# A change to a kernel

A Trainium2 kernel in Tile. Each change is traced through the code before it is run; then its result is given, and at the end why.

## The inputs

From the reference program:

~~~python
kernel_name = 'mk_gnn_resnorm_d2_gnn_r8_6a76eb'
~~~

The reference program's inputs, by name, type and shape:

~~~text
x: float32 [6250, 128]
src: int32 [100000]
dst: int32 [100000]
edge_attr_64: float32 [100000, 64]
L0_gnn_W_edge: float32 [64, 128]
L0_gnn_W_ne: float32 [256, 128]
L0_gnn_b_ne: float32 [128]
L0_gnn_W_self: float32 [128, 128]
L0_gnn_b_self: float32 [128]
L1_gnn_w_l: float32 [128, 128]
L1_gnn_b_l: float32 [128]
L1_gnn_w_r: float32 [128, 128]
L1_gnn_b_r: float32 [128]
L1_gnn_att: float32 [4, 32]
L1_gnn_bias: float32 [128]
L1_gnn_ln_w: float32 [128]
L1_gnn_ln_b: float32 [128]
~~~

## The kernel

This version passes the check below. Parts that the changes do not touch are left out, as marked.

~~~python
import itertools
from contextlib import ExitStack
import concourse.bass as bass
import concourse.tile as tile
from concourse import mybir
from concourse.masks import make_identity
from concourse._compat import with_exitstack
F32 = mybir.dt.float32
F32R = mybir.dt.float32r
I32 = mybir.dt.int32
AF = mybir.ActivationFunctionType
OP = mybir.AluOpType
AX = mybir.AxisListType
SP = mybir.EngineType.SP
P = 128
N = 6250
E = 100000
D = 128
DE = 64
H, C = 4, 32
SLOPE = 0.2
EPS = 1e-5
NB = -(-N // P)
NP = NB * P
TAIL = N - (NB - 1) * P
BG = 7
NG = NB // BG
G = 4
CH = 16
T = 784
NR = NP + P
HW = C + 1
BIG = 1e30
W = 96
GN = T // G
S = G * P
LAG = 2
def least(g):
    return N * (max(g - LAG, 0) / GN) ** 2
FINAL = [next((c for c in range(GN - 1) if least(c + 1) - 1 >= (b + 1) * P), GN - 1) for b in range(NB)]
TV = -(-E // P)
NOWHERE = 1e6
RAW = 12
MACROS = (12,) * 15 + (9, 7)
AHEAD = 4
BUFS = 30
MG = max(MACROS)
HV = C + 2
CR, CC = 125, 800
TR = 112
LAST = E - (P - 1) * T
K0 = G
K1 = 3 * G
RA, RB = 2, 4
W0 = D + 1
WX = D
WM = WX + H
W1 = WM + H * HW
@with_exitstack
def gnn_resnorm(
    ctx: ExitStack,
    tc: tile.TileContext,
    x, src, dst, ea, w_edge, w_ne, b_ne, w_self, b_self,
    w_l, b_l, w_r, b_r, att, bias, ln_w, ln_b, out,
):
    nc = tc.nc
    PSUM = bass.MemoryType.PSUM
    const = ctx.enter_context(tc.tile_pool(name="const", bufs=1))
    dram = ctx.enter_context(tc.tile_pool(name="dram", bufs=1, space=bass.MemoryType.DRAM))
    xw_t = dram.tile([NP, D], F32, name="xw_t")
    xl_t = dram.tile([NP, D], F32, name="xl_t")
    def blocks(t, c0, c1, g):
        return t[g * BG * P:(g + 1) * BG * P, c0:c1].rearrange("(b p) d -> p b d", p=P)
    const_t = {}
    def keep(name, *shape, dtype=F32):
        const_t[name] = const.tile(list(shape), dtype, name=name)
        return const_t[name]
# ... lines 78 to 84 left out
    dpad = dram.tile([1, E + 2 * S], F32, name="dpad")
    src_i = keep("src_i", P, T, dtype=I32)
    dl = keep("dl", P, T)
    nb = keep("nb", P, GN)
    sel = keep("sel", P, GN)
    iota_w, iota_p = keep("iota_w", P, W), keep("iota_p", P, 1)
    lself = keep("lself", P, NB, H)
    x1 = keep("x1", P, NB, D)
    xl = keep("xl", P, NB, D)
    stat = keep("stat", P, NB, nc.vector.BN_AGGR_DIM)
    ring = keep("ring", P, BUFS, G, D)
    def over(t, n):
        return t.unsqueeze(1).to_broadcast([t.shape[0], n, t.shape[1]])
    def spread(t, n):
        return t.unsqueeze(2).to_broadcast([t.shape[0], t.shape[1], n])
    def moments(pool, y):
        n = y.shape[1]
        st = pool.tile([P, n, nc.vector.BN_STATS_DIM], F32, name=f"ln_st{n}")
        mv = pool.tile([P, n, nc.vector.BN_AGGR_DIM], F32, name=f"ln_mv{n}")
        for b in range(n):
            nc.vector.bn_stats(st[:, b, :], y[:, b, :])
            nc.vector.bn_aggr(mv[:, b, :], st[:, b, :])
        rs = pool.tile([P, n], F32, name=f"ln_rs{n}")
        nc.vector.tensor_scalar(rs, mv[:, :, 1], EPS, None, op0=OP.add)
        nc.scalar.activation(rs, rs, AF.Sqrt)
        return mv, rs
    def normed(pool, y, z, mv, rs, act=False):
        n = y.shape[1]
        nc.vector.reciprocal(rs, rs)
        if act:
            nm = pool.tile([P, n], F32, name=f"ln_nm{n}")
            nc.vector.scalar_tensor_tensor(nm, mv[:, :, 0], -1.0, rs, op0=OP.mult, op1=OP.mult)
            for b in range(n):
                nc.scalar.activation(z[:, b, :], y[:, b, :], AF.Identity, bias=nm[:, b:b + 1], scale=rs[:, b:b + 1])
            return
        for b in range(n):
            nc.vector.tensor_scalar(z[:, b, :], y[:, b, :], mv[:, b, 0:1], rs[:, b:b + 1],
                                    op0=OP.subtract, op1=OP.mult)
    def first_nodes(pool, bank, lag):
        XB = {}
        def load(g):
            xb = XB[g] = pool.tile([P, BG, D], F32, name="xb", bufs=3)
            b0 = g * BG
            if g < NG - 1:
                nc.sync.dma_start(xb, x[b0 * P:(b0 + BG) * P, :].rearrange("(b p) d -> p b d", p=P))
            else:
                nc.vector.memset(xb[:, BG - 1, :], 0.0)
                nc.sync.dma_start(xb[:, 0:BG - 1, :],
                                  x[b0 * P:(NB - 1) * P, :].rearrange("(b p) d -> p b d", p=P))
                nc.sync.dma_start(xb[0:TAIL, BG - 1, :], x[(NB - 1) * P:, :])
        load(0)
        yield
        load(1)
        yield
        load(2)
        banks, turned, xw = {}, {}, {}
        for b in range(NB + lag):
            yield
            if b < NB:
                g, i = divmod(b, BG)
                p = banks[b] = bank()
                nc.tensor.transpose(p[:, 2 * D:3 * D], XB[g][:, i, :], ident)
                xT = turned[b] = pool.tile([P, D], F32, name="nT", bufs=4)
# ... lines 148 to 152 left out
            if i == 0:
                xw[g] = pool.tile([P, BG, D], F32, name="xw", bufs=2)
            p = banks.pop(b)
            nc.tensor.matmul(p[:, 0:2 * D], turned.pop(b), w_xs, start=True, stop=True)
            nc.vector.tensor_add(xw[g][:, i, :], p[:, 0:D], b_xs[:, 0:D])
            nc.vector.tensor_add(x1[:, b, :], p[:, D:2 * D], b_xs[:, D:])
# ... lines 159 to 164 left out
    def first_output(pool, b0, s):
        n = s.shape[1]
        bs = slice(b0, b0 + n)
        rc = pool.tile([P, n], F32, name=f"rc{n}")
        nc.vector.tensor_scalar(rc, s[:, :, D], 1.0, None, op0=OP.max)
        nc.vector.reciprocal(rc, rc)
        y = pool.tile([P, n, D], F32, name=f"y{n}")
        nc.vector.tensor_tensor(y, s[:, :, 0:D], spread(rc, D), op=OP.mult)
        nc.vector.tensor_add(y, y, x1[:, bs, :])
        return y, *moments(pool, y)
    def turn(b, bank):
        nc.tensor.transpose(bank[:, 2 * D:3 * D], x1[:, b, :], ident)
    def times_lr(pool, bank):
        xT = pool.tile([P, D], F32, name="xT")
        nc.scalar.copy(xT, bank[:, 2 * D:3 * D])
        nc.tensor.matmul(bank[:, 0:2 * D], xT, w_lr, start=True, stop=True)
    def second_input(pool, banks, b0, r):
        n = r.shape[1]
        bs = slice(b0, b0 + n)
        for b in range(n):
            nc.vector.tensor_add(xl[:, b0 + b, :], banks[b][:, 0:D], b_lr[:, 0:D])
            nc.vector.tensor_add(r[:, b, 0:D], banks[b][:, D:2 * D], b_lr[:, D:])
        y = pool.tile([P, n, D], F32, name=f"y{n}")
        nc.vector.tensor_add(y, xl[:, bs, :], r[:, :, 0:D])
        nc.vector.scalar_tensor_tensor(y, y, SLOPE, y, op0=OP.mult, op1=OP.max)
        nc.vector.tensor_tensor(y, y, over(att_b, n), op=OP.mult)
        nc.vector.tensor_reduce(lself[:, bs, :], y.rearrange("p b (h c) -> p b h c", h=H), AX.X, OP.add)
    def ready(pool, b0, n, lnw_r=lnw_b):
        bs = slice(b0, b0 + n)
        st = pool.tile([P, n, nc.vector.BN_STATS_DIM], F32, name=f"rd_st{n}")
        for b in range(n):
            nc.vector.bn_stats(st[:, b, :], xl[:, b0 + b, :])
            nc.vector.bn_aggr(stat[:, b0 + b, :], st[:, b, :])
        nc.vector.tensor_tensor(xl[:, bs, :], xl[:, bs, :], over(lnw_r, n), op=OP.mult)
    def gather(to, table, index, t):
        nc.gpsimd.indirect_dma_start(
            out=to, out_offset=None, in_=table[0:min(table.shape[0], NP), :],
            in_offset=bass.IndirectOffsetOnAxis(ap=index[:, t:t + 1], axis=0))
    def tiles_of(g):
        return range(g * G, min((g + 1) * G, TV))
    XG = {}
    slots = itertools.cycle(range(BUFS))
    def gather_group(g, table):
        XG[g] = ring[:, next(slots)]
        if len(tiles_of(g)) < G:
            nc.vector.memset(XG[g], 0.0)
        for t in tiles_of(g):
            gather(XG[g][:, t - g * G, :], table, src_i, t)
    with tc.tile_pool(name="p0", bufs=1) as pool, tc.tile_pool(name="p0p", bufs=1, space=PSUM) as ps, \
            tc.manual_schedule():
        LR = T // TR - 1
        FULL = E // P
        def rows_of(name, ap, pad):
            rows = pool.tile([TR, LR + 1, P], I32, name=name)
            nc.vector.memset(rows[:, LR, :], pad)
            o = LR * TR
            nc.sync.dma_start(rows[:, 0:LR, :], ap[0:o * P].rearrange("(c r p) -> r c p", r=TR, p=P))
            nc.sync.dma_start(rows[0:FULL - o, LR, :], ap[o * P:FULL * P].rearrange("(r p) -> r p", p=P))
            return rows
        def spare_row(rows, ap):
            r = FULL - LR * TR
            nc.sync.dma_start(rows[r:r + 1, LR, 0:E - FULL * P], ap[FULL * P:E].rearrange("(r p) -> r p", r=1))
        def turned(rows, name):
            rf = pool.tile([TR, LR + 1, P], F32, name=name)
            for c in range(LR + 1):
                nc.vector.tensor_copy(rf[:, c, :], rows[:, c, :])
                pt = ps.tile([P, TR], F32, name="pt", bufs=2)
                nc.tensor.transpose(pt, rf[:, c, :], ident[0:TR, 0:TR])
                yield c, pt
        def on_each(t, ap):
            nc.sync.dma_start(t, bass.AP(tensor=ap.tensor, offset=ap.offset, ap=[[0, P], [1, D]]))
        nodes = first_nodes(pool, lambda: ps.tile([P, 4 * D], F32, name="bank", bufs=4), 2)
        make_identity(nc, ident)
        s_rows = rows_of("s_rows", src, 0)
        nc.scalar.dma_start(fst, bass.AP(tensor=dst.tensor, offset=dst.offset, ap=[[S, 1], [S, GN], [1, 1]]))
        nc.scalar.dma_start(w_xs[:, 0:D], w_ne[0:D, :])
        nc.scalar.dma_start(w_xs[:, D:], w_self)
        next(nodes)
        d = pool.tile([CR, CC + 1], I32, name="d")
        nc.vector.memset(d[:, CC:], 2 * N)
        nc.sync.dma_start(d[0:CR - 1], bass.AP(tensor=dst.tensor, offset=dst.offset, ap=[[CC, CR - 1], [1, CC + 1]]))
        nc.vector.memset(ones, 1.0)
        nc.gpsimd.affine_select(out=valid, in_=ones[:, 0:1], pattern=[[0, 1]], compare_op=OP.is_gt, fill=0.0,
                                base=TAIL, channel_multiplier=-1)
        lim = pool.tile([1, GN], F32, name="lim")
        for t, step, base, p in ((lim, GN, -LAG, 0), (iota_w, W, 0, 0), (iota_p, 1, 0, 1)):
            nc.gpsimd.iota(t, pattern=[[1, step]], base=base, channel_multiplier=p, allow_small_or_imprecise_dtypes=True)
        spare_row(s_rows, src)
        for k, v in enumerate((b_ne, b_self)):
            on_each(b_xs[:, k * D:(k + 1) * D], v)
        nc.sync.dma_start(d[CR - 1:CR, 0:CC], dst[E - CC:E].rearrange("(p t) -> p t", p=1))
        next(nodes)
        we2 = pool.tile([P, D], F32, name="we2")
        wn2 = pool.tile([P, D], F32, name="wn2")
        nc.sync.dma_start(we2[0:DE], w_edge)
        nc.sync.dma_start(we2[DE:], w_edge)
        nc.sync.dma_start(wn2, w_ne[D:, :])
        next(nodes)
        d_rows = rows_of("d_rows", dst, int(NOWHERE))
        spare_row(d_rows, dst)
        nc.sync.dma_start(w_lr[:, 0:D], w_l)
        nc.sync.dma_start(w_lr[:, D:], w_r)
        for t, v in ((b_lr[:, 0:D], b_l), (b_lr[:, D:], b_r), (att_b, att), (bias_b, bias), (lnw_b, ln_w), (lnb_b, ln_b)):
            on_each(t, v)
        def sources():
            before = None
            for c, pt in itertools.chain(turned(s_rows, "s_f"), ((None, None),)):
                if before is not None:
                    nc.vector.tensor_copy(src_i[:, before[0] * TR:(before[0] + 1) * TR], before[1])
                    if before[0] == 0:
                        for g in range(RAW):
                            gather_group(g, x)
                before = c, pt
        def w_product():
            pt = ps.tile([P, TR + D], F32, name="one")
            nc.tensor.transpose(pt[:, 0:D], we2, ident)
            weT = pool.tile([P, D], F32, name="weT")
            nc.vector.tensor_copy(weT, pt[:, 0:D])
            pw = ps.tile([P, TR + D], F32, name="one")
            nc.tensor.matmul(pw[:, 0:D], weT, wn2, start=True, stop=True)
            nc.vector.memset(wc, 0.0)
            nc.vector.tensor_copy(wc[0:DE, 0:D], pw[0:DE, 0:D])
            nc.vector.tensor_copy(wc[DE:, D:], pw[DE:, 0:D])
        nbad = pool.tile([CR, 1], F32, name="nbad")
        def unsorted_pairs():
            df = pool.tile([CR, CC], F32, name="df")
            nc.vector.tensor_copy(df, d[:, 0:CC])
            nc.sync.dma_start(dpad[0:1, 1:1 + E].rearrange("o (p t) -> (o p) t", p=CR), df)
            fill = pool.tile([1, 2 * S], F32, name="fill")
            nc.vector.memset(fill, NOWHERE)
            nc.sync.dma_start(dpad[0:1, 0:1], fill[:, 0:1])
            nc.sync.dma_start(dpad[0:1, 1 + E:], fill[:, 1:])
            bad = pool.tile([CR, CC], F32, name="bad")
            nc.vector.tensor_tensor(bad, d[:, 0:CC], d[:, 1:], op=OP.is_gt)
            nc.vector.tensor_reduce(nbad, bad, AX.X, OP.add)
        def bad_windows():
            tot = ps.tile([P, TR + D], F32, name="one")
            nc.tensor.matmul(tot[0:1, 0:1], ones[0:CR, 0:1], nbad, start=True, stop=True)
            nc.vector.memset(fst[:, 0:1], 0)
            nc.vector.tensor_copy(fst_f, fst)
            span = pool.tile([1, 2, GN], F32, name="span")
            nc.vector.memset(span[:, 0, GN - 1:], float(N))
            nc.vector.tensor_copy(span[:, 0, 0:GN - 1], fst_f[:, 1:])
            nc.vector.tensor_sub(span[:, 0, :], span[:, 0, :], fst_f)
            nc.vector.tensor_scalar(span[:, 0, :], span[:, 0, :], float(W), None, op0=OP.is_ge)
            nc.vector.tensor_scalar(lim, lim, 0.0, N ** 0.5 / GN, op0=OP.max, op1=OP.mult)
            nc.vector.tensor_tensor(lim, lim, lim, op=OP.mult)
            nc.vector.tensor_scalar(lim, lim, 0.5, None, op0=OP.subtract)
            nc.vector.tensor_tensor(span[:, 1, :], fst_f, lim, op=OP.is_lt)
            nspan = pool.tile([1, 1], F32, name="nspan")
            nc.vector.tensor_reduce(nspan, span, AX.XY, OP.add)
            nc.vector.tensor_tensor(flag, tot[0:1, 0:1], nspan, op=OP.add)
        def destinations():
            pb = ps.tile([P, TR + D], F32, name="one")
            nc.tensor.matmul(pb[:, 0:GN], ones[0:1, :], fst_f, start=True, stop=True)
            bb = pool.tile([P, GN], F32, name="bb")
            nc.vector.tensor_copy(bb, pb[:, 0:GN])
            nc.vector.tensor_scalar(nb, bb, iota_p, -1.0, op0=OP.add, op1=OP.mult)
            step = pool.tile([P, GN], F32, name="step")
            nc.vector.memset(step, 0.0)
            nc.vector.tensor_sub(step[:, 1:], bb[:, 1:], bb[:, 0:GN - 1])
            nc.vector.tensor_scalar(sel, step, iota_p, None, op0=OP.is_equal)
            for c, pt in turned(d_rows, "d_f"):
                nc.vector.tensor_sub(dl[:, c * TR:(c + 1) * TR].rearrange("p (g k) -> p g k", k=G),
                                     pt.rearrange("p (g k) -> p g k", k=G),
                                     spread(bb[:, c * TR // G:(c + 1) * TR // G], G))
                yield
        def biases():
            nc.vector.tensor_add(b_lr[:, 0:D], b_lr[:, 0:D], bias_b)
            nc.vector.tensor_sub(b_lr[:, D:], b_lr[:, D:], bias_b)
        sources()
        rest = None
        for b, _ in enumerate(nodes):
            if b == 4:
                unsorted_pairs()
            elif b == 8:
                bad_windows()
            elif b == 12:
                w_product()
            elif b == 16:
                rest = destinations()
            elif b == 40:
                biases()
            if rest is not None:
                next(rest, None)
    def near():
        ctx = ExitStack()
        with ctx:
            keep = ctx.enter_context(tc.tile_pool(name="near", bufs=1))
            sum_t = dram.tile([NR, W0], F32, name="sum_t")
            xr_t = dram.tile([NR, D], F32, name="xr_t")
            out_t = dram.tile([NR, H * HV], F32, name="out_t")
            kps = ctx.enter_context(tc.tile_pool(name="nearp", bufs=1, space=PSUM))
            rows_q = kps.tile([P, W + D], F32, name="rows_q")
# ... lines 359 to 361 left out
            zero = keep.tile([P, H * HV], F32, name="zero")
# ... lines 363 to 367 left out
            def onehot(pool, g, dtype):
                a = pool.tile([P, G, W], dtype, name="a")
                nc.vector.tensor_tensor(a, over(iota_q, G), spread(dl[:, g * G:(g + 1) * G], W), op=OP.is_equal)
                return a
            def first_row(g):
                return nc.values_load(fst[0:1, g:g + 1], engines=(SP,), min_val=0, max_val=N - 1,
                                      skip_runtime_bounds_check_because="a destination, from 0 to N - 1")
            with tc.tile_pool(name="e0", bufs=3) as pool, tc.tile_pool(name="e0p", bufs=2, space=PSUM) as ps, \
                    tc.tile_pool(name="e0q", bufs=1, space=PSUM) as ps1, tc.manual_schedule():
                msgs = []
                for i in range(3):
                    m = pool.tile([P, G, 2, W0], F32R, name=f"msg{i}", bufs=1)
                    nc.vector.memset(m[:, :, 0, D:].bitcast(F32), 1.0)
                    nc.vector.memset(m[:, :, 1, D:].bitcast(F32), 0.0)
                    msgs.append(m)
                pt = ps1.tile([P, 2, G // 2, P], F32, name="pt")
                EF, FT, PX, XS, PH, OH, PA, WIN = {}, {}, {}, {}, {}, {}, {}, {}
                def load_edges(c):
                    f = EF[c] = pool.tile([P, CH, DE], F32, name="ef")
                    t0 = c * CH
                    full = min(t0 + CH, E // P)
                    if full < t0 + CH:
                        nc.vector.memset(f[:, full - t0:, :], 0.0)
                    nc.sync.dma_start(f[:, 0:full - t0, :],
                                      ea[t0 * P:full * P, :].rearrange("(t p) d -> p t d", p=P))
                    if full < t0 + CH:
                        nc.sync.dma_start(f[0:E - full * P, full - t0, :], ea[full * P:E, :])
                def turn_edges(g):
                    c, o = divmod(g * G, CH)
                    for i in range(G // 2):
                        nc.tensor.transpose(pt[:, g % 2, i, :], EF[c][:, o + 2 * i:o + 2 * i + 2, :], ident)
                def copy_edges(g):
                    FT[g] = pool.tile([P, G // 2, P], F32, name="fT")
                    nc.scalar.copy(FT[g], pt[:, g % 2])
                def turn_sources(g):
                    PX[g] = ps.tile([P, G, D], F32, name="ph", bufs=3)
                    for j in range(G):
                        nc.tensor.transpose(PX[g][:, j, :], XG[g][:, j, :], ident)
                def copy_sources(g):
                    XS[g] = pool.tile([P, G, D], F32, name="xs", bufs=2)
                    nc.scalar.copy(XS[g], PX.pop(g))
                def project(g):
                    ph = PH[g] = ps.tile([P, G, D], F32, name="ph", bufs=3)
                    fT = FT.pop(g)
                    for i in range(G // 2):
                        nc.tensor.matmul(ph[:, 2 * i:2 * i + 2, :], fT[:, i, :], wc, start=i == 0 or g >= RAW,
                                         stop=g >= RAW, skip_group_check=g < RAW)
                    if g < RAW:
                        xs = XS.pop(g)
                        for j in range(G):
                            nc.tensor.matmul(ph[:, j, :], xs[:, j, :], w_xs[:, 0:D], start=False, stop=j == G - 1,
                                             skip_group_check=True)
                def add_sources(g):
                    nc.vector.tensor_add(PH[g], PH[g], over(b_xs[:, 0:D], G) if g < RAW else XG[g])
                    XG.pop(g)
                def upper(g):
                    nc.scalar.activation(msgs[g % 3][:, :, 0, 0:D], PH[g], AF.Relu)
                def lower(g):
                    msg = msgs[g % 3]
                    nc.vector.scalar_tensor_tensor(msg[:, :, 1, 0:D], PH.pop(g), 0.0,
                                                   msg[:, :, 0, 0:D].bitcast(F32), op0=OP.max, op1=OP.subtract)
                def sum_up(g):
                    pa = PA[g] = ps.tile([W, 2, W0], F32, name="pa")
                    a = OH.pop(g)
                    for j in range(G):
                        nc.tensor.matmul(pa, a[:, j, :], msgs[g % 3][:, j], start=j == 0, stop=j == G - 1)
                    if g > 0:
                        nc.tensor.matmul(pa[0:1, 0, :], sel[0:W, g:g + 1], WIN[g - 1], start=False, stop=True,
                                         skip_group_check=True)
                def window(g):
                    WIN[g] = pool.tile([W, W0], F32, name="win", bufs=4)
                    nc.vector.tensor_reduce(WIN[g], PA.pop(g).rearrange("p k c -> p c k"), AX.X, OP.add)
                def store_window(g):
                    nc.sync.dma_start(sum_t[bass.ds(first_row(g), W), :], WIN[g])
                    WIN.pop(g - 1, None)
                def rows_of(t, b0, n):
                    return t[b0 * P:(b0 + n) * P, :].rearrange("(b p) d -> p b d", p=P)
                SUMS, ROWS, NORM, BANK = {}, {}, {}, {}
                def f_load(b0, n):
                    SUMS[b0] = pool.tile([P, n, W0], F32, name=f"s{n}")
                    nc.sync.dma_start(SUMS[b0], rows_of(sum_t, b0, n))
                def f_mean(b0, n):
                    NORM[b0] = first_output(pool, b0, SUMS.pop(b0))
                def f_norm(b0, n):
                    y, mv, rs = NORM.pop(b0)
                    normed(pool, y, x1[:, b0:b0 + n, :], mv, rs)
                def f_turn(b0, n):
                    BANK[b0] = [ps1.tile([P, 3 * D], F32, name="pw") if n == 1 else
                                ps.tile([P, G * D], F32, name="ph", bufs=3) for _ in range(n)]
                    for i, p in enumerate(BANK[b0]):
                        turn(b0 + i, p)
                def f_times(b0, n):
                    for p in BANK[b0]:
                        times_lr(pool, p)
                def f_rows(b0, n):
                    ROWS[b0] = pool.tile([P, n, D], F32, name=f"r{n}")
                    second_input(pool, BANK.pop(b0), b0, ROWS[b0])
                def f_store(b0, n):
                    nc.sync.dma_start(rows_of(xl_t, b0, n), xl[:, b0:b0 + n, :])
                    nc.sync.dma_start(rows_of(xr_t, b0, n), ROWS.pop(b0))
                BEFORE = 4
                last = sum(c == GN - 1 for c in FINAL)
                steps = {}
                for b in range(NB - last):
                    for i, f in ((1, f_load), (3, f_mean), (4, f_norm), (5, f_turn), (6, f_times), (7, f_rows),
                                 (8, f_store)):
                        steps.setdefault(FINAL[b] + BEFORE + i, []).append((f, b, 1))
                for i, f in enumerate((f_load, f_mean, f_norm, f_turn, f_times, f_rows, f_store)):
                    steps.setdefault(GN + BEFORE + (0 if i == 0 else 7 + i), []).append((f, NB - last, last))
                PEs, DVEs, SPs = (f_turn, f_times), (f_mean, f_norm, f_rows), (f_load, f_store)
                def block_steps(s, kinds):
                    for f, b, n in steps.get(s, ()):
                        if f in kinds:
                            f(b, n)
                for c in range(2):
                    load_edges(c)
                for s in range(-2, max(steps) + 1):
                    def group(i):
                        return s - i if 0 <= s - i < GN else None
                    def do(f, i):
                        if group(i) is not None:
                            f(group(i))
                    if group(0) is not None and s * G % CH == 0 and s * G // CH + 2 < T // CH:
                        load_edges(s * G // CH + 2)
                    if 0 <= s and s + RAW < GN:
                        gather_group(s + RAW, xw_t)
                    do(copy_edges, -1)
                    if group(0) is not None and s < RAW:
                        copy_sources(s)
                    do(project, 0)
                    do(turn_edges, -2)
                    if group(-1) is not None and s + 1 < RAW:
                        turn_sources(s + 1)
                    do(add_sources, 1)
                    do(upper, 1)
                    if group(2) is not None:
                        OH[s - 2] = onehot(pool, s - 2, F32R)
                    do(window, 4)
# ... lines 506 to 511 left out
            with tc.tile_pool(name="e1", bufs=3) as pool, tc.tile_pool(name="e1m", bufs=2) as mp, \
                    tc.tile_pool(name="e1c", bufs=1) as cp, \
                    tc.tile_pool(name="e1p", bufs=2, space=PSUM) as ps, \
                    tc.tile_pool(name="e1q", bufs=1, space=PSUM) as ps1, tc.manual_schedule():
                att_c = cp.tile([P, 1], F32, name="att_c")
                nc.sync.dma_start(att_c, att.rearrange("h (c o) -> (h c) o", o=1))
                attw = {}
                for mg in sorted(set(MACROS)):
                    attw[mg] = cp.tile([P, (H + 1) * mg], F32, name=f"attw{mg}")
# ... lines 521 to 524 left out
                XR, DS, PZ, Z, OH, V, PA, WIN, OUTS = {}, {}, {}, {}, {}, {}, {}, {}, {}
                def load_rows(g):
                    XR[g] = pool.tile([W, D], F32, name="xr", bufs=9)
                    nc.sync.dma_start(XR[g], xr_t[bass.ds(first_row(g), W), :])
                    DS[g] = pool.tile([W, S], F32, name="ds", bufs=9)
                    nc.sync.dma_start(DS[g], bass.AP(tensor=dpad.tensor, offset=dpad.offset + 1 + g * S,
                                                     ap=[[0, W], [1, S]]))
                def onehot_t(g):
                    nc.scalar.activation(DS[g], DS[g], AF.Abs, bias=nb[0:W, g:g + 1])
                    nc.scalar.activation(DS[g], DS[g], AF.Relu, bias=ones[0:W, 0:1], scale=-1.0)
                def both(g):
                    pz = PZ[g] = ps.tile([P, S], F32, name="pz")
                    for j in range(G):
                        nc.tensor.matmul(pz[:, j * P:(j + 1) * P], XG[g][:, j, :], ident, is_transpose=True,
                                         start=j == 0, stop=False, skip_group_check=True)
                    nc.tensor.matmul(pz, XR.pop(g), DS.pop(g), start=False, stop=True, skip_group_check=True)
                def copy_both(g):
                    Z[g] = pool.tile([P, S], F32, name="z")
                    nc.scalar.copy(Z[g], PZ[g])
                def leaky(g):
                    nc.vector.scalar_tensor_tensor(Z[g], Z[g], SLOPE, PZ.pop(g), op0=OP.mult, op1=OP.max)
                class Macro:
                    def __init__(self, g0, mg):
                        self.g0, self.mg, self.R = g0, mg, H * mg
# ... lines 549 to 553 left out
                def logits(g):
                    m = of[g]
                    i = g - m.g0
                    if i == 0:
                        m.plg = ps.tile([m.R, S], F32, name="plg")
                    nc.tensor.matmul(m.plg, attw[m.mg][:, m.mg - i:m.mg - i + m.R], Z.pop(g), start=i == 0,
                                     stop=i == m.mg - 1)
                carry = cp.tile([1, H], F32, name="carry")
                nc.vector.memset(carry, -BIG)
                def m_load(m):
                    m.dm = mp.tile([m.R, S + 2], F32, name="dm")
                    for h in range(H):
                        nc.sync.dma_start(m.dm[h * m.mg:(h + 1) * m.mg, :],
                                          bass.AP(tensor=dpad.tensor, offset=dpad.offset + m.g0 * S,
                                                  ap=[[S, m.mg], [1, S + 2]]))
                def m_logits(m):
                    m.lg = mp.tile([m.R, S], F32, name="lg")
                    nc.scalar.copy(m.lg, m.plg)
                    m.pen = mp.tile([m.R, S + 1], F32, name="pen")
                    nc.vector.tensor_tensor(m.pen, m.dm[:, 1:], m.dm[:, 0:S + 1], op=OP.not_equal)
                    nc.vector.tensor_scalar(m.pen, m.pen, -BIG, None, op0=OP.mult)
                def m_forward(m):
                    m.fw = mp.tile([m.R, S], F32, name="fw", bufs=1)
                    nc.vector.tensor_tensor_scan(m.fw, m.pen[:, 0:S], m.lg, -BIG, op0=OP.add, op1=OP.max)
                def m_back(m):
                    m.sm = mp.tile([m.R, S], F32, name="sm", bufs=1)
                    nc.vector.tensor_tensor_scan(m.sm[:, ::-1], m.pen[:, S:0:-1], m.fw[:, ::-1], -BIG,
                                                 op0=OP.add, op1=OP.max)
                    m.ends = mp.tile([m.R, 2], F32, name="ends")
                    nc.vector.tensor_scalar(m.ends[:, 0:1], m.dm[:, S:S + 1], m.dm[:, 0:1], -BIG,
                                            op0=OP.not_equal, op1=OP.mult)
                    nc.vector.tensor_copy(m.ends[:, 1:2], m.fw[:, S - 1:S])
                def m_ends(m):
                    m.pe = ps1.tile([P, S], F32, name="pw")
                    for i in range(2):
                        nc.tensor.transpose(m.pe[0:1, i * P:i * P + m.R], m.ends[:, i:i + 1], ident[0:m.R, 0:m.R])
                def m_groups(m):
                    mg = m.mg
                    seq = mp.tile([1, 2, H, mg + 1], F32, name="seq")
# ... lines 593 to 597 left out
                    run = mp.tile([1, H, mg + 1], F32, name="run")
# ... lines 599 to 603 left out
                    m.prev_r = mp.tile([1, H, mg], F32, name="prev_r")
                    nc.vector.tensor_copy(m.prev_r, run[:, :, 0:mg])
                def m_before(m):
                    m.pv = ps1.tile([P, S], F32, name="pw")
                    nc.tensor.matmul(m.pv[0:m.R, 0:1], m.prev_r.rearrange("p h g -> p (h g)"), ones[0:1, 0:1],
                                     start=True, stop=True)
                def m_maxima(m):
                    R = m.R
                    prev = mp.tile([R, 1], F32, name="prev")
                    nc.vector.tensor_copy(prev, m.pv[0:R, 0:1])
                    fp = mp.tile([R, S], F32, name="fp", bufs=1)
                    nc.vector.tensor_scalar(fp, m.dm[:, 1:S + 1], m.dm[:, 0:1], -BIG, op0=OP.not_equal, op1=OP.mult)
                    m.mx = mp.tile([R, S], F32, name="mx")
                    nc.vector.scalar_tensor_tensor(m.mx, fp, prev, m.sm, op0=OP.add, op1=OP.max)
                    nc.vector.tensor_sub(m.lg, m.lg, m.mx)
                    m.sc = mp.tile([R, 1], F32, name="sc")
# ... lines 620 to 623 left out
                def by_edge(m, i, t):
                    m.pw = ps1.tile([P, S], F32, name="pw")
                    for j in range(G):
                        nc.tensor.transpose(m.pw[:, j * m.R:(j + 1) * m.R], t[:, j * P:(j + 1) * P],
                                            ident[0:m.R, 0:m.R])
                def keep_by_edge(m, i):
                    nc.scalar.copy(m.wm[:, :, i].rearrange("p j h g -> p j (h g)"),
                                   m.pw[:, 0:G * m.R].rearrange("p (j r) -> p j r", j=G))
                def m_weights(m):
                    R = m.R
                    m.wm = mp.tile([P, G, 2, H, m.mg], F32, name="wm")
                    dg = mp.tile([R, R], F32, name="dg")
                    nc.vector.tensor_scalar(dg, ident[0:R, 0:R], m.sc, None, op0=OP.mult)
                    nc.vector.scalar_tensor_tensor(m.mx, m.pen[:, 1:], -1.0, m.mx, op0=OP.is_lt, op1=OP.mult)
                    by_edge(m, 0, m.lg)
                    nc.tensor.matmul(m.pw[:, G * R:(G + 1) * R], ones[0:R, :], dg, start=True, stop=True)
                def m_left(m):
                    keep_by_edge(m, 0)
                    m.cb = mp.tile([P, H, m.mg], F32, name="cb")
                    nc.vector.tensor_copy(m.cb, m.pw[:, G * m.R:(G + 1) * m.R].rearrange("p (h g) -> p h g", h=H))
                    by_edge(m, 1, m.mx)
                def m_ready(m):
                    keep_by_edge(m, 1)
                M_STEPS = (m_logits, m_forward, m_back, m_ends, m_groups, m_before, m_maxima, m_weights, m_left,
                           m_ready)
                def values_w(u):
                    m = of[u]
                    V[u] = pool.tile([P, G, H, HV], F32, name="v")
                    nc.scalar.copy(V[u][:, :, :, 0:2], m.wm[:, :, :, :, u - m.g0].rearrange("p j k h -> p j h k"))
                def values(u):
                    m = of[u]
                    nc.vector.tensor_tensor(V[u][:, :, :, 2:], XG.pop(u).rearrange("p j (h c) -> p j h c", h=H),
                                            m.wm[:, :, 0, :, u - m.g0].unsqueeze(3).to_broadcast([P, G, H, C]),
                                            op=OP.mult)
                def sums(u):
                    m = of[u]
                    a, v = OH.pop(u), V.pop(u)
                    pa = PA[u] = ps.tile([W, H * HV], F32, name="pa")
# ... lines 662 to 664 left out
                    if u > 0:
                        old = pool.tile([W, H, HV], F32, name="old")
# ... lines 667 to 670 left out
                def keep_sums(u):
                    WIN[u] = pool.tile([W, H * HV], F32, name="win", bufs=4)
                    nc.scalar.copy(WIN[u], PA[u])
                def store_sums(u):
                    nc.sync.dma_start(out_t[bass.ds(first_row(u), W), :], WIN.pop(u))
                def out_load(b0, n):
                    OUTS[b0] = pool.tile([P, n, H, HV], F32, name=f"s{n}")
                    nc.sync.dma_start(OUTS[b0], out_t[b0 * P:(b0 + n) * P, :].rearrange("(b p) (h c) -> p b h c",
                                                                                        p=P, h=H))
                def out_weights(b0, n):
                    bs = slice(b0, b0 + n)
                    s = OUTS[b0]
                    m0 = pool.tile([P, n, H], F32, name=f"m0{n}")
                    nc.vector.tensor_scalar(m0, s[:, :, :, 0], 0.5, -BIG, op0=OP.is_lt, op1=OP.mult)
                    nc.vector.tensor_add(m0, m0, s[:, :, :, 1])
                    mm = pool.tile([P, n, H], F32, name=f"mm{n}")
                    nc.vector.tensor_tensor(mm, lself[:, bs, :], m0, op=OP.max)
                    f = pool.tile([P, 2, n, H], F32, name=f"f{n}")
# ... lines 689 to 692 left out
                def output(b0, n):
                    bs = slice(b0, b0 + n)
                    s, f = OUTS.pop(b0)
                    den = pool.tile([P, n, H], F32, name=f"den{n}")
# ... lines 697 to 707 left out
                def plan(s, f, *of_what):
                    at.setdefault(s, []).append((f, of_what))
                def planned(s, only=None, but=()):
                    for f, of_what in at.get(s, ()):
                        if f not in but and (only is None or f in only):
                            f(*of_what)
# ... lines 714 to 745 left out
                FIRST = (m_load, out_load, m_logits)
# ... lines 747 to 772 left out
    def far():
        with tc.tile_pool(name="far", bufs=1) as keep:
            sum_t = [dram.tile([NR, W0], F32, name=f"sum_t{k}") for k in range(K0)]
            run_t = [dram.tile([NR, W1], F32, name=f"run_t{k}") for k in range(K1)]
            earlier = keep.tile([P, P], F32, name="earlier")
            nc.gpsimd.affine_select(out=earlier, in_=ones, pattern=[[-1, P]], compare_op=OP.is_gt, fill=0.0,
                                    base=0, channel_multiplier=1)
            spare = keep.tile([P, 1], F32, name="spare")
            nc.gpsimd.iota(spare, pattern=[[0, 1]], base=NP, channel_multiplier=1,
                           allow_small_or_imprecise_dtypes=True)
            def edges_of(name, ap, fill):
                t = keep.tile([P, T], I32, name=name)
                nc.vector.memset(t, fill)
                for p0, p1 in ((0, 112), (112, P - 1)):
                    nc.sync.dma_start(t[p0:p1], ap[p0 * T:p1 * T].rearrange("(p t) -> p t", t=T))
                nc.sync.dma_start(t[P - 1:P, 0:LAST], ap[(P - 1) * T:E].rearrange("(p t) -> p t", p=1))
                return t
            src_i = edges_of("src_j", src, 0)
            dst_i = edges_of("dst_j", dst, N)
            dst_f = keep.tile([P, T], F32, name="dst_f")
            nc.vector.tensor_copy(dst_f, dst_i)
            dst_s = keep.tile([P, T], F32, name="dst_s")
            nc.vector.tensor_scalar(dst_s, dst_f, spare, None, op0=OP.subtract)
            put_i = keep.tile([P, T], I32, name="put_i")
            with tc.tile_pool(name="z0", bufs=1) as pool:
                zero = pool.tile([P, NR // P * W0], F32, name="zero")
# ... lines 799 to 801 left out
            def same(ps, pool, g):
                pd = ps.tile([P, G, P], F32, name="pd", bufs=2)
                for j in range(G):
                    t = g * G + j
                    nc.tensor.transpose(pd[:, j, :], dst_f[:, t:t + 1].to_broadcast([P, P]), ident)
                eq = pool.tile([P, G, P], F32, name="eq")
                nc.vector.tensor_tensor(eq, pd, spread(dst_f[:, g * G:(g + 1) * G], P), op=OP.is_equal)
                return eq
            with tc.tile_pool(name="f0", bufs=3) as pool, tc.tile_pool(name="f0p", bufs=2, space=PSUM) as ps:
                msgs = []
                for i in range(3):
                    m = pool.tile([P, G, W0], F32, name=f"msg{i}", bufs=1)
                    nc.vector.memset(m[:, :, D:], 1.0)
                    msgs.append(m)
                EF, XG = {}, {}
                def load_edges(c):
                    f = EF[c] = pool.tile([P, CH, DE], F32, name="ef")
                    t0 = c * CH
                    v = ea[0:(P - 1) * T, :].rearrange("(p t) d -> p t d", t=T)
                    for p0, p1 in ((0, 112), (112, P - 1)):
                        nc.sync.dma_start(f[p0:p1], v[p0:p1, t0:t0 + CH, :])
                    e0 = (P - 1) * T + t0 if t0 < LAST else t0
                    nc.sync.dma_start(f[P - 1:P], ea[e0:e0 + CH, :].rearrange("(p t) d -> p t d", p=1))
                def gather0(g):
                    XG[g] = pool.tile([P, G, D], F32, name="xg", bufs=4)
                    for j in range(G):
                        gather(XG[g][:, j, :], xw_t, src_i, g * G + j)
# ... lines 829 to 834 left out
                for g in range(T // G):
# ... lines 836 to 841 left out
                    cnt = pool.tile([P, G], F32, name="cnt")
                    tmp = pool.tile([P, G, P], F32, name="tmp")
                    nc.vector.tensor_tensor(tmp, eq, over(earlier, G), op=OP.mult)
                    nc.vector.tensor_reduce(cnt, tmp, AX.X, OP.add)
                    first = pool.tile([P, G], F32, name="first")
# ... lines 847 to 849 left out
                    pt = ps.tile([P, G // 2, P], F32, name="pt")
                    for a in range(G // 2):
                        nc.tensor.transpose(pt[:, a, :], EF[c][:, o + 2 * a:o + 2 * a + 2, :], ident)
                    fT = pool.tile([P, G // 2, P], F32, name="fT")
                    nc.scalar.copy(fT, pt)
                    ph = ps.tile([P, G, D], F32, name="ph")
# ... lines 856 to 861 left out
                    rows = pool.tile([P, G, W0], F32, name="rows")
                    for a in range(G // 2):
                        pa = ps.tile([P, 2, W0], F32, name="pa")
# ... lines 865 to 874 left out
            with tc.tile_pool(name="m1", bufs=2) as pool, tc.tile_pool(name="m1p", bufs=2, space=PSUM) as ps:
                for g in range(NG):
                    b0 = g * BG
                    s = pool.tile([P, K0, BG, W0], F32, name="s")
# ... lines 879 to 884 left out
                    r = pool.tile([P, BG, W1], F32, name="r")
                    nc.gpsimd.memset(r[:, :, WM:], 0.0)
                    banks = []
                    for b in range(BG):
                        banks.append(ps.tile([P, 3 * D], F32, name="pw", bufs=BG))
# ... lines 890 to 896 left out
            with tc.tile_pool(name="f1", bufs=3) as pool, tc.tile_pool(name="f1s", bufs=2) as pool2, \
                    tc.tile_pool(name="f1p", bufs=1, space=PSUM) as ps:
                XG, RG = {}, {}
                def gather_xl(g):
                    XG[g] = pool.tile([P, G, D], F32, name="xg", bufs=RB)
                    for j in range(G):
                        gather(XG[g][:, j, :], xl_t, src_i, g * G + j)
                def gather_run(g):
                    RG[g] = pool.tile([P, G, W1], F32, name="rg", bufs=RB)
                    for j in range(G):
                        t = g * G + j
                        gather(RG[g][:, j, :], run_t[t % K1], dst_i, t)
# ... lines 909 to 911 left out
                for g in range(T // G):
# ... lines 913 to 915 left out
                    e = pool2.tile([P, G, D], F32, name="e")
# ... lines 917 to 919 left out
                    lg = pool2.tile([P, G, H], F32, name="lg")
                    nc.vector.tensor_reduce(lg, e.rearrange("p g (h c) -> p g h c", h=H), AX.X, OP.add)
                    eq = same(ps, pool2, g)
                    pen = pool2.tile([P, G, P], F32, name="pen")
                    nc.vector.tensor_scalar(pen, eq, 1.0, BIG, op0=OP.subtract, op1=OP.mult)
                    mx = pool2.tile([P, G, H], F32, name="mx")
                    for j in range(G):
                        pb = ps.tile([P, H, P], F32, name="pb", bufs=4)
                        for h in range(H):
                            nc.tensor.transpose(pb[:, h, :], lg[:, j, h:h + 1].to_broadcast([P, P]), ident)
                        ml = pool2.tile([P, H, P], F32, name="ml")
# ... lines 931 to 933 left out
                    w = pool2.tile([P, G, 2, H], F32, name="w")
# ... lines 935 to 937 left out
                    v = pool2.tile([P, G, H, HW], F32, name="v")
# ... lines 939 to 945 left out
                    for a in range(G // 2):
                        pa = ps.tile([P, 2, H * HW], F32, name="pa", bufs=2)
# ... lines 948 to 961 left out
            with tc.tile_pool(name="n2f", bufs=1) as pool:
                for g in range(NG):
                    bs = slice(g * BG, (g + 1) * BG)
                    s = pool.tile([P, K1, BG, W1 - WX], F32, name="s")
                    for k in range(K1):
                        (nc.sync, nc.scalar)[k % 2].dma_start(s[:, k], blocks(run_t[k], WX, W1, g))
                    m = pool.tile([P, BG, H], F32, name="m")
# ... lines 969 to 971 left out
                    f = pool.tile([P, K1 + 1, BG, H], F32, name="f")
# ... lines 973 to 976 left out
                    a = pool.tile([P, BG, H, HW], F32, name="a")
# ... lines 978 to 984 left out
                    rc = pool.tile([P, BG, H], F32, name="rc")
# ... lines 986 to 994 left out
    with tc.tile_pool(name="n2", bufs=3) as pool, tc.tile_pool(name="n2p", bufs=1, space=PSUM) as ps:
        nc.vector.tensor_scalar(stat[:, NB - 1, :], stat[:, NB - 1, :], valid, None, op0=OP.mult)
        def total(one):
            p = ps.tile([P, 1], F32, name="tot")
            nc.tensor.matmul(p, ones, one, start=True, stop=True)
            r = pool.tile([P, 1], F32, name="mean", bufs=2)
            nc.vector.tensor_scalar(r, p, 1.0 / N, None, op0=OP.mult)
            return r
        one = pool.tile([P, 1], F32, name="one")
        nc.vector.tensor_reduce(one, stat[:, :, 0], AX.X, OP.add)
        mean = total(one)
        dev = pool.tile([P, NB], F32, name="dev", bufs=1)
# ... lines 1007 to 1010 left out
        two = pool.tile([P, 1], F32, name="two")
# ... lines 1012 to 1016 left out
        mi = pool.tile([P, 1], F32, name="mi", bufs=1)
        nc.vector.scalar_tensor_tensor(mi, mean, -1.0, inv, op0=OP.mult, op1=OP.mult)
        wn = pool.tile([P, D], F32, name="wn", bufs=1)
        nc.vector.scalar_tensor_tensor(wn, lnw_b, mi, lnb_b, op0=OP.mult, op1=OP.add)
        for g in range(NG):
            b0 = g * BG
            bs = slice(b0, b0 + BG)
            y = pool.tile([P, BG, D], F32, name="y")
            nc.vector.scalar_tensor_tensor(y, xl[:, bs, :], inv, x1[:, bs, :], op0=OP.mult, op1=OP.add)
            nc.vector.tensor_add(y, y, over(wn, BG))
            z = pool.tile([P, BG, D], F32, name="z")
# ... lines 1028 to 1033 left out
_INS = ["x", "src", "dst", "edge_attr_64", "L0_gnn_W_edge", "L0_gnn_W_ne", "L0_gnn_b_ne", "L0_gnn_W_self",
        "L0_gnn_b_self", "L1_gnn_w_l", "L1_gnn_b_l", "L1_gnn_w_r", "L1_gnn_b_r", "L1_gnn_att", "L1_gnn_bias",
        "L1_gnn_ln_w", "L1_gnn_ln_b"]
_OUTS = [((N, D), "float32")]
def kernel(**inputs):
# ... lines 1039 to 1045 left out
    for name in _INS:
        a = _np.ascontiguousarray(inputs[name])
        arrays[f"in_{name}_dram"] = a
        args.append(nc.dram_tensor(f"in_{name}_dram", a.shape, _mybir.dt.from_np(a.dtype), kind="ExternalInput").ap())
    for i, (shape, dtype) in enumerate(_OUTS):
        dt = _mybir.dt.from_np(_np.dtype(dtype))
        args.append(nc.dram_tensor(f"out_{i}_dram", shape, dt, kind="ExternalOutput").ap())
# ... lines 1053 to 1058 left out
~~~

## The check

Each version is built for the chip and then run in the instruction-level simulator with its race detector on. The run must end, and the outputs must be finite and agree with the reference within bounds. A version can fail by a data race, a semaphore race, a deadlock, NaN or inf, wrong values, a read of memory that it has not written, or a refusal by the build. The simulator fills memory that was never written with NaN and refuses most reads of bytes that still belong to an earlier tile. Tile gives a tile its slot at its first write; tiles of one tag take their slots in the order in which the code first writes them, while other ready work may be reordered; a deadlock over slots is found when the kernel is built.

## Change 1, to the kernel above

~~~diff
--- before.py
+++ after.py
@@ -40,7 +40,7 @@
 FINAL = [next((c for c in range(GN - 1) if least(c + 1) - 1 >= (b + 1) * P), GN - 1) for b in range(NB)]
 TV = -(-E // P)
 NOWHERE = 1e6
-RAW = 12
+RAW = 15
 MACROS = (12,) * 15 + (9, 7)
 AHEAD = 4
 BUFS = 30
@@ -183,6 +183,7 @@
         bs = slice(b0, b0 + n)
         for b in range(n):
             nc.vector.tensor_add(xl[:, b0 + b, :], banks[b][:, 0:D], b_lr[:, 0:D])
+        for b in range(n):
             nc.vector.tensor_add(r[:, b, 0:D], banks[b][:, D:2 * D], b_lr[:, D:])
         y = pool.tile([P, n, D], F32, name=f"y{n}")
         nc.vector.tensor_add(y, xl[:, bs, :], r[:, :, 0:D])
@@ -239,10 +240,11 @@
         nc.scalar.dma_start(fst, bass.AP(tensor=dst.tensor, offset=dst.offset, ap=[[S, 1], [S, GN], [1, 1]]))
         nc.scalar.dma_start(w_xs[:, 0:D], w_ne[0:D, :])
         nc.scalar.dma_start(w_xs[:, D:], w_self)
-        next(nodes)
         d = pool.tile([CR, CC + 1], I32, name="d")
         nc.vector.memset(d[:, CC:], 2 * N)
         nc.sync.dma_start(d[0:CR - 1], bass.AP(tensor=dst.tensor, offset=dst.offset, ap=[[CC, CR - 1], [1, CC + 1]]))
+        nc.sync.dma_start(d[CR - 1:CR, 0:CC], dst[E - CC:E].rearrange("(p t) -> p t", p=1))
+        next(nodes)
         nc.vector.memset(ones, 1.0)
         nc.gpsimd.affine_select(out=valid, in_=ones[:, 0:1], pattern=[[0, 1]], compare_op=OP.is_gt, fill=0.0,
                                 base=TAIL, channel_multiplier=-1)
@@ -252,7 +254,6 @@
         spare_row(s_rows, src)
         for k, v in enumerate((b_ne, b_self)):
             on_each(b_xs[:, k * D:(k + 1) * D], v)
-        nc.sync.dma_start(d[CR - 1:CR, 0:CC], dst[E - CC:E].rearrange("(p t) -> p t", p=1))
         next(nodes)
         we2 = pool.tile([P, D], F32, name="we2")
         wn2 = pool.tile([P, D], F32, name="wn2")
@@ -324,24 +325,27 @@
             nc.vector.memset(step, 0.0)
             nc.vector.tensor_sub(step[:, 1:], bb[:, 1:], bb[:, 0:GN - 1])
             nc.vector.tensor_scalar(sel, step, iota_p, None, op0=OP.is_equal)
-            for c, pt in turned(d_rows, "d_f"):
-                nc.vector.tensor_sub(dl[:, c * TR:(c + 1) * TR].rearrange("p (g k) -> p g k", k=G),
-                                     pt.rearrange("p (g k) -> p g k", k=G),
-                                     spread(bb[:, c * TR // G:(c + 1) * TR // G], G))
+            yield
+            before = None
+            for c, pt in itertools.chain(turned(d_rows, "d_f"), ((None, None),)):
+                if before is not None:
+                    t0, t1 = before[0] * TR, (before[0] + 1) * TR
+                    nc.vector.tensor_sub(dl[:, t0:t1].rearrange("p (g k) -> p g k", k=G),
+                                         before[1].rearrange("p (g k) -> p g k", k=G),
+                                         spread(bb[:, t0 // G:t1 // G], G))
+                before = c, pt
                 yield
         def biases():
             nc.vector.tensor_add(b_lr[:, 0:D], b_lr[:, 0:D], bias_b)
             nc.vector.tensor_sub(b_lr[:, D:], b_lr[:, D:], bias_b)
         sources()
+        unsorted_pairs()
+        bad_windows()
         rest = None
         for b, _ in enumerate(nodes):
-            if b == 4:
-                unsorted_pairs()
-            elif b == 8:
-                bad_windows()
-            elif b == 12:
+            if b == 12:
                 w_product()
-            elif b == 16:
+            elif b == 20:
                 rest = destinations()
             elif b == 40:
                 biases()
@@ -466,14 +470,14 @@
                     nc.sync.dma_start(rows_of(xl_t, b0, n), xl[:, b0:b0 + n, :])
                     nc.sync.dma_start(rows_of(xr_t, b0, n), ROWS.pop(b0))
                 BEFORE = 4
-                last = sum(c == GN - 1 for c in FINAL)
+                last = sum(c >= GN - 2 for c in FINAL)
                 steps = {}
+                WAY = (f_load, f_mean, f_norm, f_turn, f_times, f_rows, f_store)
                 for b in range(NB - last):
-                    for i, f in ((1, f_load), (3, f_mean), (4, f_norm), (5, f_turn), (6, f_times), (7, f_rows),
-                                 (8, f_store)):
+                    for i, f in zip((1, 3, 4, 5, 6, 7, 8) if FINAL[b] < GN - 10 else (0, 2, 2, 4, 4, 5, 5), WAY):
                         steps.setdefault(FINAL[b] + BEFORE + i, []).append((f, b, 1))
-                for i, f in enumerate((f_load, f_mean, f_norm, f_turn, f_times, f_rows, f_store)):
-                    steps.setdefault(GN + BEFORE + (0 if i == 0 else 7 + i), []).append((f, NB - last, last))
+                for i, f in enumerate(WAY):
+                    steps.setdefault(GN + BEFORE + (i - 1 if i < 2 else i), []).append((f, NB - last, last))
                 PEs, DVEs, SPs = (f_turn, f_times), (f_mean, f_norm, f_rows), (f_load, f_store)
                 def block_steps(s, kinds):
                     for f, b, n in steps.get(s, ()):
~~~

### Trace

1. Hunks in order.
 - `RAW` 12→15: ring slots filled from `x`, the branch in `project` and `add_sources`, the gather distance.
 - `second_input`: one loop becomes two, writing `xl` and `r` from the banks.
 - Preamble: `next(nodes)` moves after the `d` DMAs, and the last-row DMA of `d` moves earlier.
 - `destinations`: one extra yield, and the subtraction runs one chunk late; tags `pt`, `dl`, `bb`.
 - `unsorted_pairs` and `bad_windows` run before the node loop; `destinations` starts at 20.
 - e0 block schedule: `last`, offsets from `WAY`, tags `s{n}`, `y{n}`, `r{n}`, banks `ph` and `pw`.

2. RAW, gather side. `sources` gathers once the first `src_i` copy is emitted, which fills columns 0 to 111. Fifteen groups need columns 0 to 59. They take ring slots 0 to 14 of `BUFS = 30`. In e0, step 0 gathers group 15 into slot 15. Step 15 gathers group 30 into slot 0, whose last reader `add_sources(0)` was emitted at step 1. The last gather is group 195 at s=180, slot 15, last held by group 165. `add_sources(165)` is at s=166. `tiles_of(195)` is 780 and 781, so the memset still covers the other half. Closed by `if 0 <= s and s + RAW < GN`.

3. RAW, compute side. `turn_sources(s + 1)` runs while s+1<15, `copy_sources(s)` while s<15, and `project` takes the raw branch for g<15. At s=14, PX[14] was written at s=13, is copied, then popped. At s=15 the matmuls use `start=... or g >= RAW`. In a raw group only i=0 carries the start flag. The Trainium skill, PSUM page, says that flag clears the bits of the whole bank: columns of i=1 then overwrite and set bits, and the four source matmuls add. `b_xs` is added for g<15, and `xw_t` rows, which include that bias through `tensor_add(xw...)`, from 15 on. Both give one value.

4. `ph` has three slots. At step s: PH[s-1] is waiting for its readers, PH[s] is new, PX[s+1] is new. PX[s] was copied before `project(s)`. The three extra raw steps repeat this state and add no fourth live tile.

5. `second_input`. The `xl` writes and `r` writes are disjoint. Each add has one PSUM input and an SBUF bias, legal for VectorE. The next add reads both after both loops. Closed.

6. `d`. The memset writes column 800 of 125 rows, the first DMA rewrites rows 0 to 123 with 801 elements, and the moved DMA fills row 124, columns 0 to 799. Row 124 keeps 2N in column 800. All 125×801 elements exist before `unsorted_pairs`. Row 123's extra element is dst[99200], inside the 100000 edges.

7. Early calls. Does `bad_windows` read something unwritten? `ones`, `lim` and `fst` are filled in the preamble, and `nbad` by `tensor_reduce(nbad, bad...)` just before. `tot` takes the single `one` bank and is read by the `flag` add before `w_product` at b=12. `fst_f` exists long before b=20. No producer of these lies in the node loop, so no queue cycle forms.

8. `destinations`. Three `next(nodes)` use up load 0, load 1 and the first loop yield, so the enumeration has NB+2-1=50 trips, b=0 to 49. At b=20 it stops at the new yield. At b=21 chunk 0 is transposed. At b=22 chunk 1 is transposed and chunk 0 subtracted. At b=27 chunk 6 is transposed and chunk 5 subtracted. At b=28 the chained (None, None) brings chunk 6's subtraction, t0=672, t1=784, `bb` 168:196. All of `dl` is written with 21 trips spare. `pt` holds two slots: chunk c+1 is written only after chunk c-1 is subtracted. Closed.

9. Block schedule numbers. `least(c+1)` is 6250((c-1)/196)². FINAL[42]=185, FINAL[43]=188, FINAL[44]=190, FINAL[45]=192, FINAL[46]=194, FINAL[47]=FINAL[48]=195. So `last` goes from 2 to 3, and single blocks end at 45. Threshold 186 gives the short offsets to blocks 43, 44 and 45.
 - 42: load 190, mean 192, norm 193, turn 194, times 195, rows 196, store 197.
 - 43: load 192, mean and norm 194, turn and times 196, rows and store 197.
 - 44: 194, 196, 198, 199. 45: 196, 198, 200, 201.
 - 46 to 48: load 199, mean 200, norm 202, turn 203, times 204, rows 205, store 206.

10. `pw` has one slot. Block 42's rows and block 43's turn share step 196. Is that a new coincidence? Under the old offsets block 43's rows fell at 188+11=199 and block 44's turn at 190+9=199, so the same order within a step already had to build. 43 to 44 is rows 197, turn 198, and 44 to 45 is rows 199, turn 200: separate steps.

11. Same-step pairs. The `zip` appends mean before norm and turn before times, and `block_steps` walks in that order within one kind. Rows and store are different kinds: `ROWS.pop(b0)` needs the DVE call before the SP call. The per-step calls are in left-out lines 506 to 511, so that order is not visible.

12. Loads one step earlier. `do(window, 4)` makes window c at step c+4. Blocks 43 to 45 load at c+4, and blocks 46 to 48 load at 199, where window 195 is made. The load sees the final rows only if `store_window` sits at lag 4 ahead of the SP block steps. That line too is left out. `BEFORE = 4` equals the window's lag, which is compatible, but the printed lines do not prove it. Given that program order, Tile's tracking on `sum_t` makes the load wait for the store's completion.

13. Three banks in `f_turn`. Steps from 203 have no live group tile in `ph`: the final `add_sources` and `upper` are at 196, and `lower` must precede `window` at 199. Three `ph` tiles fit three slots, turned at 203, multiplied at 204, read at 205. PSUM: ph 3, pa 2, pt 1, pw 1, `rows_q` 1, in total 8.

14. Rows of the last batch are 5888 to 6271, inside NR=6400. The e0 SBUF growth is mostly one block in s, y and r: about (516+512+512)·3=4620 bytes. Const is about 131 KB and e0 about 60 KB, against about 212,800 bytes, so it fits. Whether e1 also uses `last` for its `s{n}` tile is in left-out lines 714 to 745. e1 is the fuller pool, its total cannot be formed, and that stays a residual risk.

15. Weighing. Every visible slot, bank, first write and index closes. The riskiest new access is the load of `sum_t` at step 199, beside window 195. It is supported by `BEFORE = 4` and `do(window, 4)` but depends on an unseen call order. Should that order be otherwise, finite wrong sums or a build failure would follow. The forecast is a pass.

Verdict before the run: it passes the check (chance of passing: 72 in 100).

### Result

The version passed the check. It also gave the right result on a Trainium2 chip.

## Why change 1 passed

A near version deadlocked:

~~~text
DeadlockException: Deadlock detected!
Tile pw_9327 (needed by I-9328, InstMatmult from kernel.py::176) is waiting for a slot of tag 'pw' (without tag= or offset=, a tile's tag is its name) of pool 'e0q' (bufs=1); all of that tag's slots are held by pw_9300.
If the tiles on a line above must be live at the same time, raise bufs= for their tag or give some of them another tag.
  line 1057, in kernel: with _tile.TileContext(nc) as tc:
~~~

From that version to this one:

~~~diff
--- before.py
+++ after.py
@@ -475,5 +475,5 @@
                 WAY = (f_load, f_mean, f_norm, f_turn, f_times, f_rows, f_store)
                 for b in range(NB - last):
-                    for i, f in zip((1, 3, 4, 5, 6, 7, 8) if FINAL[b] < GN - 10 else (0, 2, 2, 3, 3, 4, 4), WAY):
+                    for i, f in zip((1, 3, 4, 5, 6, 7, 8) if FINAL[b] < GN - 10 else (0, 2, 2, 4, 4, 5, 5), WAY):
                         steps.setdefault(FINAL[b] + BEFORE + i, []).append((f, b, 1))
                 for i, f in enumerate(WAY):
~~~

The tightest place is tag `pw` of pool `e0q`: one slot, taken by each single block's `f_turn` and last read by its `f_rows`. The switch from long to short offsets falls between blocks 42 and 43, since `FINAL[b] < GN - 10` means below 186, and FINAL[42]=185, FINAL[43]=188.

Block 42 keeps the long way: turn at 194, times at 195, rows at 196. With the near version's `(0, 2, 2, 3, 3, 4, 4)`, block 43 turns at 188+4+3=195, a step before the rows of block 42 that would free the slot. Under `tc.manual_schedule()` its first matmul waits for a reader placed later, and that reader is itself held up behind work that waits for this matmul, so the build reports `pw` held. The message names the tiles and kernel.py line 176, which by the hunk headers is the transpose in `turn`, but no block; that `pw_9327` is block 43's and `pw_9300` block 42's follows from this arithmetic, since no other single block turns at a step before the rows of the block ahead of it.

`(0, 2, 2, 4, 4, 5, 5)` puts block 43's turn at 196, the same step as block 42's rows. The old offsets already had such a pair: rows of 43 and turn of 44 at 199. Later pairs are separate: rows 197 then turn 198, rows 199 then turn 200. The deciding rule, from code and message, is that a one-slot tag's last reader must not wait on its next first write or on work held up behind that write; under `tc.manual_schedule()`, placing the reader before the write rules this out, provided that the reader and what it waits for need no slot that only later work frees.

The trace in hindsight. The forecast was right. Step 10 decided it, with the dates from step 9: it found the meeting at 196 and its precedent at 199, both of which recount correctly. Step 2 is false where it says of slot 0 "whose last reader `add_sources(0)` was emitted at step 1": for g < `RAW` that function reads `b_xs`, and the last reader is `turn_sources(0)` at step -1. Slot 0 is still free when group 30 arrives at step 15. Steps 10 to 12 rested on the left-out order within a step. The result settles that this order builds, that `store_window` serves the load at 199, and that e1 fits, the doubt of step 14.

To carry over. When step offsets change for only some blocks, tabulate turn and rows for the last block on the old offsets and the first on the new, and check that the one-slot bank's last reader is placed before the next first write.
